# A change to a kernel

A Trainium2 kernel in raw Bass. Each change is traced through the code before it is run; then its result is given, and at the end why.

## The inputs

From the reference program:

~~~python
kernel_name = 'mk_metaformer_d1_conv_nhwc256_r4_3808c6'
~~~

The reference program's inputs, by name, type and shape:

~~~text
x: float32 [4, 32, 32, 64]
L0_conv_ln_g: float32 [64]
L0_conv_ln_b: float32 [64]
L0_conv_in_proj_w: float32 [256, 64]
L0_conv_conv_w: float32 [128, 4]
L0_conv_conv_b: float32 [128]
L0_conv_x_proj_w: float32 [36, 128]
L0_conv_dt_proj_w: float32 [128, 4]
L0_conv_dt_proj_b: float32 [128]
L0_conv_A_log: float32 [128, 16]
L0_conv_D: float32 [128]
L0_conv_out_proj_w: float32 [64, 128]
L0_conv_proj_w: float32 [64, 64]
L0_conv_proj_b: float32 [64]
L0_conv_skip_scale: float32 [1]
L0_ffn_gate_w: float32 [64, 8]
L0_ffn_gate_b: float32 [8]
L0_ffn_w1: float32 [8, 64, 256]
L0_ffn_b1: float32 [8, 256]
L0_ffn_w2: float32 [8, 256, 64]
L0_ffn_b2: float32 [8, 64]
~~~

## The kernel

This version passes the check below. Parts that the changes do not touch are left out, as marked.

~~~python
from contextlib import ExitStack
import concourse.bass as bass
from concourse import mybir
ALU = mybir.AluOpType
ACT = mybir.ActivationFunctionType
AX = mybir.AxisListType.X
F32 = mybir.dt.float32
BF16 = mybir.dt.bfloat16
I32 = mybir.dt.int32
P = 128
B, H, W, C = 4, 32, 32, 64
L = H * W
T = L // P
DI = 2 * C
N = 16
R = 4
TAPS = 4
HALF = 512
E, F = 8, 256
# ... lines 20 to 22 left out
HX = C + E
CHUNKS = [(e, k0, k1) for e in range(E) for k0, k1 in ((0, 3), (3, ET))]
BLOCKS = 2 * E
BAR = 2.0 ** 100
R_RES, R_PRB, R_ID, ROW = C, 2 * C, 2 * C + 1, 2 * C + 2
LT = 2
LW = LT * P
UNITS = [(b, 0, T) for b in range(B - 1)] + [(B - 1, 0, T - LT), (B - 1, T - LT, LT)]
V = len(UNITS)
LAST, CARRY = V - 1, V - 2
# ... lines 33 to 36 left out
        self.eng, self.sem, self.base, self.steps, self.n = eng, sem, turn * steps, steps, 0
# ... lines 38 to 44 left out
def metaformer_layer(nc, x, ln_g, ln_b, in_proj_w, conv_w, conv_b, x_proj_w, dt_proj_w, dt_proj_b, A_log,
# ... lines 46 to 50 left out
    bc_rows = nc.dram_tensor("bc_rows", (B, 2 * N, L), F32, kind="Internal").ap()
    with ExitStack() as ctx:
        def sb(name, shape, dt=F32):
            return ctx.enter_context(nc.sbuf_tensor(name, shape, dt))
        def sem(name):
            return ctx.enter_context(nc.semaphore(name))
        Bp = ctx.enter_context(nc.psum_tensor("Bp", [P, L], F32))
        Cp = ctx.enter_context(nc.psum_tensor("Cp", [P, L], F32))
        Yp = ctx.enter_context(nc.psum_tensor("Yp", [P, L], F32))
        M0 = ctx.enter_context(nc.psum_tensor("M0", [P, HALF], F32))
        M1 = ctx.enter_context(nc.psum_tensor("M1", [P, HALF], F32))
        ident = sb("ident", [P, P])
# ... lines 63 to 68 left out
        invC = sb("invC", [C, C])
# ... lines 70 to 84 left out
        pb = sb("pb", [1, C])
        last1 = sb("last1", [1, C + 1])
        gfold = sb("gfold", [C, C + 1])
        skcol = sb("skcol", [P, 1])
        cen = sb("cen", [C, C])
        sk = sb("sk", [C, C])
# ... lines 91 to 97 stand in the diff
        b1c = sb("b1c", [P, 2 * E])
        b2s = sb("b2s", [P, E, C])
# ... lines 100 to 106 left out
        pwT = sb("pwT", [C, C])
        wdt = sb("wdt", [P, P])
        PW = sb("PW", [C + 1, C])
        xs_in = sb("xs_in", [P, B, T, C])
# ... lines 111 to 121 left out
        te = sb("te", [P, L])
# ... lines 123 to 125 left out
        csb = sb("csb", [P, CSLOTS, L])
        bsb = sb("bsb", [P, CSLOTS, L])
        yt = sb("yt", [P, L])
# ... lines 129 to 135 stand in the diff
        rows_ = sb("rows_", [P, 2, T, ROW])
        ld = sb("ld", [P, T, E])
        lex = sb("lex", [P, T, E])
        oh = sb("oh", [P, E, T], BF16)
        earlier = sb("earlier", [P, E, T], BF16)
        slot = sb("slot", [P, 2, T], I32)
        hx = sb("hx", [P, LT, HX])
# ... lines 143 to 172 left out
        rows_B = [four(x) for x in (trel[:, :], tabs[:, :], ex[:, :], delta[:, 0, :])]
        rows_C = [four(x) for x in (te[:, :], u[:, 0, :], bcs[:, 0, :], bcs[:, 1, :])]
        x_first, x_rest = sem("x_first"), sem("x_rest")
        w_first, w_cols, w_dt, w_in, late_in = map(sem, "w_first w_cols w_dt w_in late_in".split())
        pool_const, pool_init, pool_ident = sem("pool_const"), sem("pool_init"), sem("pool_ident")
        taps_done = sem("taps_done")
        bc_stored = sem("bc_stored")
        b_in = [sem(f"b_in{i}") for i in range(CSLOTS)]
# ... lines 181 to 188 stand in the diff
        (f_tr, f_top, f_mx, f_xcr, f_mz, f_zr, f_silu, f_gate, f_bc, f_row, f_dt, f_am, f_abs, f_exp, f_one, f_ln, f_sq, f_less, f_high, f_pick, f_delta, f_dus, f_du) = map(sem, (
# ... lines 190 to 199 stand in the diff
            sem, "b_hx d_tr d_xT d_up d_hid d_dn d_dve d_diff d_fin d_out".split())
        e_in = [sem(f"e_in{e}") for e in range(E)]
        e_out = [sem(f"e_out{i}") for i in range(2)]
        e_zero, e_tr, e_xT, e_up, e_h0, e_h1, e_dn, e_y, e_yo, e_dve, e_diff = map(sem, (
# ... lines 204 to 210 left out
        def over(col, n):
            return col.unsqueeze(2).broadcast_to([P, col.shape[1], n])
        def last(v):
            return v == LAST
        def mixer_bank(v):
            return Cp[:, 0:HALF] if last(v) else M0[:, :]
        def turn_bank(v, q):
# ... lines 218 to 223 stand in the diff
            return slice(UNITS[v][1] * P, (UNITS[v][1] + UNITS[v][2]) * P)
        HB = [slice(0, HALF), slice(HALF, L)]
# ... lines 226 to 230 left out
        def quad(v, q):
            return max(0, min(4, UNITS[v][2] - 4 * q))
        def quads(v):
            return sum((UNITS[i][2] + 3) // 4 for i in range(v))
        def sent(v):
            return 16 + 16 * sum(UNITS[i][2] for i in range(v))
# ... lines 237 to 245 stand in the diff
            if stage == "norm":
                return (M0, M1)[q][:, :]
            return (M1 if (stage, q) == ("conv", 0) else M0)[:, :]
        block = ctx.enter_context(nc.Block())
        @block.sync
        def _(sp):
            sp.dma_start(xs_in[:, 0], x_dram[0]).then_inc(x_first, 16)
            for dst, src in ((wi[:, :, :], in_proj_w.rearrange("(h p) c -> p h c", p=P)), (cw[:, :], conv_w)):
                sp.dma_start(dst, src).then_inc(w_first, 16)
# ... lines 255 to 281 left out
            def bring_C(v, n):
                k, b, c = N * v + n, UNITS[v][0], span(v)
                if k >= CSLOTS:
                    sp.wait_ge(s_pP, k - CSLOTS + 1)
                sp.dma_start(csb[:, k % CSLOTS, c], bc_rows[b, N + n:N + n + 1, c].broadcast_to([P, c.stop - c.start])
                             ).then_inc(c_in[k % CSLOTS], 16)
            def store_residual(v):
# ... lines 289 to 298 stand in the diff
                bring_B(v, 0)
                bring_B(v, 1)
                for n in range(N):
                    bring_C(v, n)
                    if n + 2 < N:
                        bring_B(v, n + 2)
                    if n == 10 and v + 1 < B:
# ... lines 306 to 319 stand in the diff
            sp.wait_ge(b_sent, sent(LAST))
            for e in range(E):
                sp.dma_start(xe[e], slots_dram[e * CAP:(e + 1) * CAP, :].rearrange("(k p) r -> p k r", p=P)
                             ).then_inc(e_in[e], 16)
            sp.wait_ge(d_fin, 1)
            b, t0, nt = UNITS[V - 1]
            sp.dma_start(out_dram[b, :, t0:t0 + nt, :], dout[:, :, :]).then_inc(d_out, 16)
            sp.wait_ge(d_out, 16)
        @block.gpsimd
        def _(pool):
# ... lines 330 to 355 left out
            po.iota(ids[:, :, :], pattern=[[L, B], [P, T]], base=0, channel_multiplier=1).then_inc(pool_init, 1)
# ... lines 357 to 361 left out
            pool.wait_ge(w_in, 16 * 9)
            po.tensor_tensor(cen[:, :], ident[0:C, 0:C], invC[:, :], ALU.subtract).then_inc(w_cen, 1)
# ... lines 364 to 369 stand in the diff
            pool.wait_ge(n_xm, 2)
            po.tensor_tensor(squares[:, T:B * T, :], rest, rest, ALU.mult).then_inc(n_sq, 1)
# ... lines 372 to 375 left out
            po.tensor_tensor(rest, rest, over(fs[:, 5, T:B * T], C), ALU.mult).then_inc(n_z, 1)
# ... lines 377 to 398 left out
            def back(v, n):
                b, t0, nt = UNITS[v]
                if n == 13:
                    if v:
                        m = UNITS[v - 1][2]
                        pool.wait_ge(b_pos, v)
                        po.tensor_tensor(earlier[:, :, 0:m], earlier[:, :, 0:m], oh[:, :, 0:m], ALU.add).then_inc(b_acc, 1)
                    if not last(v):
                        if v >= 2:
                            pool.wait_ge(b_sent, sent(v - 1))
                        po.tensor_copy(rows(v)[:, 0:nt, R_ID:R_ID + 1].bitcast(I32),
                                       ids[:, b, t0:t0 + nt].unsqueeze(2)).then_inc(b_ids, 1)
            def scatter(v, t0, t1):
                if t0 == 0:
                    pool.wait_ge(b_sent, sent(v))
                pool.wait_ge(b_idx, v + 1)
                pool.wait_ge(b_h3, v + 1)
                pool.wait_ge(b_prb, v + 1)
                pool.wait_ge(b_ids, v + 1)
                for t in range(t0, t1):
                    po.indirect_dma_start(slots_dram[:, :], bass.IndirectOffsetOnAxis(ap=slot[:, v % 2, t:t + 1], axis=0),
                                          rows(v)[:, t, :], None, bounds_check=last_slot,
                                          oob_is_err=False).then_inc(b_sent, 16)
            last_slot = po.to_reg(E * CAP - 1)
            for v in range(LAST):
                for n in range(16):
                    if v >= 2 and n < UNITS[v - 2][2]:
                        scatter(v - 2, n, n + 1)
                    if v:
                        back(v - 1, n)
# ... lines 429 to 434 stand in the diff
                                     fill[:, :].unsqueeze(1).broadcast_to([P, E * ET, ROW])).then_inc(b_sent, 16)
            def products(p):
                k, w = N * LAST + 2 * p, slice(p % 2 * 2 * LW, (p % 2 + 1) * 2 * LW)
                buf = h[:, ring(p // 2), w]
                pool.wait_ge(qc_in[p // 2], 16)
                pool.wait_ge(s_scan, k + 2)
# ... lines 441 to 448 stand in the diff
                    po.memset(xT[C:P, :, :], 0.0).then_inc(e_zero, 1)
                    pool.wait_ge(e_zero, 1)
            back(LAST, 13)
            scatter(CARRY, 0, UNITS[CARRY][2])
            pool.wait_ge(b_res, 16 * (V - 1))
# ... lines 454 to 462 left out
        def _(act):
# ... lines 464 to 466 left out
            def front(f, n):
# ... lines 468 to 491 left out
                if f == 1 and n == 2:
                    act.wait_ge(w1_zero, 1)
                    act.wait_ge(pool_const, 1)
                    ac.activation(w1s[C:HX, :, :], ident[C:HX, C:HX].unsqueeze(2).broadcast_to([E, E, F]), ACT.Copy,
                                  scale=BAR, bias=-BAR).then_inc(bars, 1)
# ... lines 497 to 513 left out
                if n in (11, 12):
                    q = n - 11
                    act.wait_ge(f_mz, 2 * f + q + 1)
                    if f >= 2:
                        act.wait_ge(b_yg, f - 1)
                    ac.activation(at_half(sz, f, q), M0[:, :], ACT.Copy).then_inc(f_zr, 1)
                if n == 12 and f == B - 1:
# ... lines 521 to 530 stand in the diff
                    act.wait_ge(s_scan, k - 2)
                ac.activation(dA[:, k % 3, c], at(delta, UNITS[v][0])[:, c], ACT.Exp, scale=aneg[:, n:n + 1]).then_inc(s_dA, 1)
            def decay_last(n):
                q = n // 4
                if q < 3:
                    act.wait_ge(s_scan, N * LAST - 2 + q)
                else:
                    act.wait_ge(s_scan, N * LAST + 4)
                ac.activation(dA[:, ring(q), n % 4 * LW:(n % 4 + 1) * LW], at(delta, B - 1)[:, span(LAST)], ACT.Exp,
                              scale=aneg[:, n:n + 1]).then_inc(s_dA, 1)
            def carry(n):
                k = N * CARRY + n
                act.wait_ge(s_scan, k + 1)
                ac.activation(hl[:, n:n + 1], h[:, k % 3, span(CARRY).stop - 1:span(CARRY).stop], ACT.Copy).then_inc(s_hl, 1)
            def inverse_root(o, nt):
                ac.activation(bs[:, o + 1, 0:nt], bs[:, o, 0:nt], ACT.Ln, scale=1.0 / C, bias=eps5[:, 0:1])
                act.drain()
                return ac.activation(bs[:, o + 2, 0:nt], bs[:, o + 1, 0:nt], ACT.Exp, scale=-0.5)
            def back(v, n):
# ... lines 550 to 589 stand in the diff
            ac.activation(squares[:, 0:T, :], fz[:, 0], ACT.Square).then_inc(n_sq, 1)
            act.wait_ge(n_var, 1)
# ... lines 592 to 594 left out
            ac.activation(fs[:, 5, 0:T], fs[:, 3, 0:T], ACT.Exp, scale=-0.5).then_inc(n_rstd, 1)
            ac.preload_act_table(ACT.Silu)
            act.wait_ge(conv_tr, 1)
# ... lines 598 to 627 left out
            act.wait_ge(w_tr, 1)
            ac.activation(pwT[:, :], M0[0:C, 0:C], ACT.Copy)
            ac.activation(b1c[:, :], M0[:, C:C + 2 * E], ACT.Copy).then_inc(w_ev, 1)
            act.drain()
            ac.activation(aneg[:, :], aneg[:, :], ACT.Copy, scale=-1.0)
            act.drain()
# ... lines 634 to 641 stand in the diff
                ac.activation(fs[:, 5, T:B * T], fs[:, 3, T:B * T], ACT.Exp, scale=-0.5).then_inc(n_root, 1)
            for v in range(LAST):
                act.wait_ge(f_delta, UNITS[v][0] + 1)
# ... lines 645 to 648 left out
                for n in range(16):
                    if n + 2 < 16:
# ... lines 651 to 661 stand in the diff
            carry(N - 1)
            for n in range(8, 12):
                decay_last(n)
            back(CARRY, 2)
# ... lines 666 to 672 stand in the diff
                act.wait_ge(e_tr, i + 1)
                if e >= 2:
                    act.wait_ge(e_up, 2 * (i - 3))
                ac.activation(xT[0:C, e % 2, k0 * P:k1 * P], Bp[0:C, 0:(k1 - k0) * P], ACT.Copy).then_inc(e_xT, 1)
            def hidden(i):
# ... lines 678 to 682 left out
                ac.activation(h0[:, e % 2, c], Cp[:, 0:w], ACT.Relu, bias=b1c[:, 2 * e:2 * e + 1]).then_inc(e_h0, 1)
# ... lines 684 to 686 left out
            def dense_hidden(j):
                act.wait_ge(d_up, j + 1)
                if j >= 2:
# ... lines 690 to 696 stand in the diff
                if i + 1 < len(CHUNKS):
                    channels(i + 1)
                hidden(i)
                if i == 3:
                    act.wait_ge(d_tr, 1)
                    ac.activation(hxT[0:HX, :], Yp[0:HX, HALF:HALF + LW], ACT.Copy).then_inc(d_xT, 1)
# ... lines 703 to 707 left out
        def _(pe):
            te_ = nc.tensor
            idn = ident[:, :]
# ... lines 711 to 713 left out
            def front(f, n):
                if n == 0:
# ... lines 716 to 722 stand in the diff
                        for t in range(4):
                            ins = te_.transpose(bank(f, "norm", q)[0:C, t * P:(t + 1) * P], fz[:, f, 4 * q + t, :],
                                                idn)
                        ins.then_inc(f_tr, 1)
                if n in (2, 4):
# ... lines 728 to 731 left out
                    dst = bank(f, "conv", q)
# ... lines 733 to 750 left out
                if n in (10, 11):
                    q = n - 10
                    if q == 0:
                        pe.wait_ge(f_am, 2 * f)
                    else:
# ... lines 756 to 761 stand in the diff
                    pe.wait_ge(b_yg, v)
                    pe.wait_ge(f_silu, b + 1)
                    for c in pieces(v):
                        te_.matmul(Yp[:, c], diagD[:, :], u[:, b % 2, c], start=True, stop=False,
                                   skip_group_check=True)
                pe.wait_ge(s_pP, k + 1)
                for c in pieces(v):
                    ins = te_.matmul(Yp[:, c], idn, prod[:, k % 4, c], start=False, stop=(n == 15),
                                     skip_group_check=True)
                ins.then_inc(s_sum, 1)
            def back(v, n):
                b, t0, nt = UNITS[v]
# ... lines 774 to 781 stand in the diff
                                   stop=False, skip_group_check=True)
                    pe.wait_ge(b_yg, v + 1)
                    for t in range(nt):
                        tok = (t0 + t) * P
                        ins = te_.matmul(mixer_bank(v)[:, t * C:(t + 1) * C], yt[:, tok:tok + P], woT[:, :], start=False,
                                         stop=(t == nt - 1), skip_group_check=True)
                    ins.then_inc(b_op, 1)
                if n in (4, 5) and quad(v, n - 4):
                    q = n - 4
                    if q == 0:
                        pe.wait_ge(b_n2, v + 1)
                    elif v < CARRY:
                        pe.wait_ge(b_n2T, quads(v) + 1)
# ... lines 795 to 840 stand in the diff
                                         oh[:, :, t:t + 1].broadcast_to([P, E, nt - 1 - t]), start=False,
                                         stop=(v == 0 and t == nt - 2), skip_group_check=True)
# ... lines 843 to 886 left out
            te_.transpose(M0[:, C:C + 2 * E], b1r[:, :], ident[0:2 * E, 0:2 * E]).then_inc(w_tr, 1)
            pe.wait_ge(w_fold, 1)
            pe.wait_ge(w_ev, 1)
# ... lines 890 to 897 stand in the diff
                        front(v + 1, n)
# ... lines 899 to 902 left out
                    if n == 0 and v:
# ... lines 904 to 909 stand in the diff
                e, k0, k1 = CHUNKS[i]
# ... lines 911 to 913 left out
                else:
                    pe.wait_ge(s_scan, N * V)
# ... lines 916 to 918 left out
            def up(i):
                e, k0, k1 = CHUNKS[i]
                pe.wait_ge(e_xT, i + 1)
                for k in range(2):
                    if i:
                        pe.wait_ge((e_h0, e_h1)[k], i)
                    else:
                        pe.wait_ge(s_mul, N * V)
                    te_.matmul(Cp[:, k * HALF:k * HALF + (k1 - k0) * P], w1s[:, e, k * P:(k + 1) * P],
                               xT[:, e % 2, k0 * P:k1 * P], start=True, stop=True).then_inc(e_up, 1)
            def down(e):
                pe.wait_ge(e_h0, 2 * e + 2)
# ... lines 931 to 964 left out
            def add_pair(p):
                k, c = N * LAST + 2 * p, span(LAST)
                if p == 0:
                    pe.wait_ge(b_yg, LAST)
                    te_.matmul(Yp[:, c], diagD[:, :], u[:, UNITS[LAST][0] % 2, c], start=True, stop=False,
                               skip_group_check=True)
                pe.wait_ge(s_pP, k + 2)
                for i in range(2):
                    ins = te_.matmul(Yp[:, c], idn, h[:, ring(p // 2), (p % 2 * 2 + i) * LW:(p % 2 * 2 + i + 1) * LW],
                                     start=False, stop=(p == 7 and i == 1), skip_group_check=True)
                ins.then_inc(s_sum, 2)
# ... lines 976 to 978 left out
            add_pair(1)
            back(CARRY, 4)
# ... lines 981 to 998 stand in the diff
            pe.wait_ge(bars, 1)
# ... lines 1000 to 1020 left out
        def _(dve):
            ve = nc.vector
            X = mybir.AxisListType.X
# ... lines 1024 to 1040 left out
            def scan_last(n):
                k, q, w = N * LAST + n, n // 4, slice(n % 4 * LW, (n % 4 + 1) * LW)
                if n % 4 == 0:
                    if q < 3:
                        dve.wait_ge(s_pP, N * LAST - 2 + q)
                    else:
                        dve.wait_ge(s_sum, N * LAST + 4)
                    dve.wait_ge(s_mul, k + 4)
                dve.wait_ge(s_hl, max(n + 1, N - 2 + min(q, 2)))
                dve.wait_ge(s_dA, k + 1)
                ve.tensor_tensor_scan(h[:, ring(q), w], dA[:, ring(q), w], Bp[:, w], hl[:, n:n + 1], ALU.mult,
                                      ALU.add).then_inc(s_scan, 1)
# ... lines 1053 to 1063 left out
            def back(v, n):
                b, t0, nt = UNITS[v]
                c = span(v)
                if n == 0:
# ... lines 1068 to 1091 stand in the diff
                    link(ve.tensor_tensor(work(1, nt), work(0, nt), over(bs[:, 12, 0:nt], E), ALU.mult))
                    link(ve.tensor_tensor(work(2, nt), work(1, nt), gb[:, :].unsqueeze(1).broadcast_to([P, nt, E]), ALU.add))
                    link(ve.tensor_reduce(bs[:, 20, 0:nt], work(2, nt), X, ALU.max))
# ... lines 1095 to 1101 stand in the diff
                    link(ve.tensor_reduce(bs[:, 21, 0:nt], work(4, nt), X, ALU.max))
                    link.end()
                    if v:
                        dve.wait_ge(b_acc, v)
                    ve.tensor_tensor(oh[:, :, 0:nt].rearrange("p e t -> p t e"), work(4, nt),
# ... lines 1107 to 1115 stand in the diff
                    if last(v):
                        ve.reciprocal(bs[:, 19, 0:nt], bs[:, 22, 0:nt])
# ... lines 1118 to 1124 stand in the diff
                        link(ve.tensor_scalar(bs[:, 24, 0:nt], column(0, nt), float(CAP), None, ALU.is_lt))
                        ve.tensor_tensor(bs[:, 23, 0:nt], bs[:, 24, 0:nt], bs[:, 19, 0:nt], ALU.mult).then_inc(b_idx, 1)
# ... lines 1127 to 1131 left out
                    ve.tensor_tensor(slot[:, v % 2, 0:nt], column(1, nt), bs[:, 24, 0:nt], ALU.add).then_inc(b_idx, 1)
# ... lines 1133 to 1197 left out
            back(CARRY, 0)
            scan_last(2)
# ... lines 1200 to 1225 stand in the diff
                link = Chain(dve, e_dve, e, 4)
                y, cl, ok, diff = (ye[:, i] for i in range(4))
                dve.wait_ge(e_dn, e + 1)
                ve.tensor_tensor(y, tiles(Bp[:, HALF:HALF + ET * C], C, ET),
                                 b2s[:, e, :].unsqueeze(1).broadcast_to([P, ET, C]), ALU.add).then_inc(e_y, 1)
                dve.wait_ge(e_y, e + 1)
                link(ve.tensor_tensor(y, y, xe[e][:, :, R_PRB:R_PRB + 1].broadcast_to([P, ET, C]), ALU.mult))
                ve.tensor_tensor(diff, y, y, ALU.subtract).then_inc(e_diff, 1)
# ... lines 1234 to 1243 left out
            link = Chain(dve, d_dve, 0, 4)
# ... lines 1245 to 1281 left out
~~~

## The check

Each version is built for the chip and then run in the instruction-level simulator with its race detector on. The run must end, and the outputs must be finite and agree with the reference within bounds. A version can fail by a data race, a semaphore race, a deadlock, NaN or inf, wrong values, a read of memory that it has not written, or a refusal by the build. The simulator fills memory that was never written with NaN and refuses most reads of bytes that still belong to an earlier tile.

## Change 1, to the kernel above

~~~diff
--- before.py
+++ after.py
@@ -91,7 +91,10 @@
         diagD = sb("diagD", [P, P])
         gw = sb("gw", [C, E])
         gb = sb("gb", [P, E])
-        ggw = sb("ggw", [C, E])
+        cgw = sb("cgw", [C, C + E])
+        PWT = sb("PWT", [C, C + 1])
+        PWc = sb("PWc", [C + 1, C + E])
+        xrT = sb("xrT", [C, L])
         w1s = sb("w1s", [P, E, F])
         w2s = sb("w2s", [P, E, 2, C])
         b1r = sb("b1r", [2 * E, P])
@@ -129,7 +132,7 @@
         yt_free = yt
         bs = sb("bs", [P, 25, T])
         sq = sb("sq", [P, T, C])
-        cg = sb("cg", [P, T, C])
+        cg = sb("cg", [P, T, C + E])
         hl = sb("hl", [P, N])
         n2 = sb("n2", [P, T, C + 1])
         bT = sb("bT", [C + 1, L])
@@ -181,8 +184,8 @@
         c_in = [sem(f"c_in{i}") for i in range(CSLOTS)]
         qb_in = [sem(f"qb_in{i}") for i in range(4)]
         qc_in = [sem(f"qc_in{i}") for i in range(4)]
-        conv_tr, conv_ev, w_cen, w_fold, w_tr, w_ev, w_mm, w_ready = map(
-            sem, "conv_tr conv_ev w_cen w_fold w_tr w_ev w_mm w_ready".split())
+        conv_tr, conv_ev, w_cen, w_fold, w_tr, w_ev, w_mm, w_ready, w_mc, w_center = map(
+            sem, "conv_tr conv_ev w_cen w_fold w_tr w_ev w_mm w_ready w_mc w_center".split())
         dt_tr, dt_ev, dt_mm, dt_ready, g_half, g_rel, g_raw = map(
             sem, "dt_tr dt_ev dt_mm dt_ready g_half g_rel g_raw".split())
         n_sum, n_xm, n_sq, n_var, n_rstd, n_root, n_z = map(sem, "n_sum n_xm n_sq n_var n_rstd n_root n_z".split())
@@ -190,10 +193,10 @@
              "f_tr f_top f_mx f_xcr f_mz f_zr f_silu f_gate f_bc f_row "
              "f_dt f_am f_abs f_exp f_one f_ln f_sq f_less f_high f_pick f_delta f_dus f_du").split())
         s_mul, s_dA, s_scan, s_pP, s_sum, s_hl = map(sem, "s_mul s_dA s_scan s_pP s_sum s_hl".split())
-        (b_yg, b_op, b_sq, b_var, b_rs, b_n2, b_tr, b_n2T, b_pr, b_t1, b_tr3, b_h3T, b_lg, b_cg, b_var3, b_rs3,
+        (b_yg, b_op, b_sq, b_rs, b_n2, b_tr, b_n2T, b_pr, b_t1, b_xt, b_xr, b_lg, b_cg, b_rs3,
          b_lgt, b_h3, b_ld, b_ex, b_oh, b_base, b_acc, b_pos, b_prb, b_ids, b_idx, b_dve, b_dve2, b_dve3, b_res,
          b_sent) = map(sem, (
-             "b_yg b_op b_sq b_var b_rs b_n2 b_tr b_n2T b_pr b_t1 b_tr3 b_h3T b_lg b_cg b_var3 b_rs3 "
+             "b_yg b_op b_sq b_rs b_n2 b_tr b_n2T b_pr b_t1 b_xt b_xr b_lg b_cg b_rs3 "
              "b_lgt b_h3 b_ld b_ex b_oh b_base b_acc b_pos b_prb b_ids b_idx b_dve b_dve2 b_dve3 b_res b_sent").split())
         fill_done, w1_zero, bars = sem("fill_done"), sem("w1_zero"), sem("bars")
         b_hx, d_tr, d_xT, d_up, d_hid, d_dn, d_dve, d_diff, d_fin, d_out = map(
@@ -218,6 +221,10 @@
             if last(v):
                 return Yp[:, 0:HALF]
             return (M1, M0 if v == CARRY else M1)[q][:, :]
+        def proj_bank(v):
+            if last(v):
+                return Cp[:, 0:HALF]
+            return (M0 if v == CARRY else M1)[:, :]
         def ring(q):
             return (N * LAST - 3 + q) % 3
         def span(v):
@@ -237,9 +244,10 @@
         def rows(v):
             return rows_[:, v % 2]
         def work(i, nt):
-            return M0[:, i * T * E:i * T * E + nt * E].rearrange("p (t e) -> p t e", e=E)
+            return M1[:, i * T * E:i * T * E + nt * E].rearrange("p (t e) -> p t e", e=E)
         def column(i, nt):
-            return M0[:, 6 * T * E + i * T:6 * T * E + i * T + nt]
+            return M1[:, 6 * T * E + i * T:6 * T * E + i * T + nt]
+        RANK = slice(6 * T * E + 2 * T, 7 * T * E + 2 * T)
         def tiles(psum, n, k=T):
             return psum.rearrange("p (t c) -> p t c", t=k)[:, :, 0:n]
         def bank(f, stage, q):
@@ -289,10 +297,10 @@
                 b, t0, nt = UNITS[v]
                 sp.wait_ge(b_t1, v + 1)
                 sp.dma_start(out_dram[b, :, t0:t0 + nt, :], rows(v)[:, 0:nt, R_RES:R_RES + C]).then_inc(b_res, 16)
-            def bring_four(q):
+            def bring_four(q, which):
                 b, c = UNITS[LAST][0], span(LAST)
-                for dst, sems, r in ((rows_B[q], qb_in, 4 * q), (rows_C[q], qc_in, N + 4 * q)):
-                    sp.dma_start(dst, bc_rows[b, r:r + 4, c].unsqueeze(0).broadcast_to([P, 4, LW])).then_inc(sems[q], 16)
+                dst, sems, r = ((rows_B[q], qb_in, 4 * q), (rows_C[q], qc_in, N + 4 * q))[which]
+                sp.dma_start(dst, bc_rows[b, r:r + 4, c].unsqueeze(0).broadcast_to([P, 4, LW])).then_inc(sems[q], 16)
             store_rows(0)
             for v in range(LAST):
                 sp.wait_ge(bc_stored, 16 * (UNITS[v][0] + 1))
@@ -306,14 +314,17 @@
                         store_rows(v + 1)
                     if v == 0 and n == 13:
                         late()
-                    if n == 11 and v:
+                    if n == 13 and v:
                         store_residual(v - 1)
-                    if v == CARRY and n == 2:
+                    if v == CARRY and n == 4:
                         sp.wait_ge(f_du, B)
                         sp.wait_ge(s_dA, N * CARRY)
                         sp.wait_ge(s_sum, N * (CARRY - 1) + 1)
-                    if v == CARRY and 2 <= n < 6:
-                        bring_four(n - 2)
+                    if v == CARRY and n in (4, 7, 10, 13):
+                        bring_four((n - 4) // 6, (n - 4) // 3 % 2)
+            for q in (2, 3):
+                bring_four(q, 0)
+                bring_four(q, 1)
             store_residual(CARRY)
             sp.wait_ge(s_pP, N * LAST)
             sp.wait_ge(s_mul, N * LAST)
@@ -364,6 +375,7 @@
             po.tensor_tensor(gfold[:, 0:C], ident[0:C, 0:C], gcol[:, :].broadcast_to([C, C]), ALU.mult)
             po.tensor_copy(gfold[:, C:C + 1], bcol[:, :])
             po.tensor_tensor(diagD[:, :], ident[:, :], Dcol[:, :].broadcast_to([P, P]), ALU.mult)
+            po.tensor_tensor(cgw[:, 0:C], ident[0:C, 0:C], invC[:, :], ALU.subtract)
             pool.wait_ge(w_cen, 1)
             po.tensor_tensor(sk[:, :], cen[:, :], skcol[0:C, :].broadcast_to([C, C]), ALU.mult).then_inc(w_fold, 1)
             rest = fz[:, 1:B].rearrange("p b t c -> p (b t) c")
@@ -429,6 +441,8 @@
                     if v + 1 < B:
                         front(v + 1, n)
                     scan(v, n)
+                    if v == CARRY and n == 15:
+                        scatter(CARRY - 1, 0, 1)
                     if v == 0 and n == 1:
                         pool.wait_ge(fill_done, 2)
                         po.dma_start(slots_dram.rearrange("(k p) r -> p k r", p=P),
@@ -441,8 +455,9 @@
                 po.tensor_tensor(buf, buf, rows_C[p // 2].rearrange("p n l -> p (n l)")[:, w], ALU.mult).then_inc(s_pP, 2)
             back(CARRY, 13)
             for p in range(N // 2):
-                scatter(CARRY - 1, p, p + 1)
                 products(p)
+                if p < 7:
+                    scatter(CARRY - 1, p + 1, p + 2)
                 if p == 0:
                     pool.wait_ge(s_sum, N * LAST)
                     pool.wait_ge(s_pP, N * LAST + 2)
@@ -521,10 +536,13 @@
                     act.drain()
                     ac.activation(at(sz, f), at(sz, f), ACT.Silu).then_inc(f_gate, 1)
                     act_set()
-                if n == 15:
-                    act.wait_ge(f_dus, f)
-                    act.wait_ge(s_mul, N * f)
-                    ac.activation(Cp[:, :], te[:, :], ACT.Copy).then_inc(f_du, 1)
+            def next_drive(f):
+                act.wait_ge(f_dus, f)
+                act.wait_ge(s_mul, N * f)
+                ac.activation(Cp[:, :], te[:, :], ACT.Copy).then_inc(f_du, 1)
+            def x_columns(b, q):
+                act.wait_ge(b_xt, 2 * b + q + 1)
+                ac.activation(xrT[:, HB[q]], M0[0:C, :], ACT.Copy).then_inc(b_xr, 1)
             def decay(v, n):
                 k, c = N * v + n, span(v)
                 if k >= 3:
@@ -550,40 +568,46 @@
                 nt = UNITS[v][2]
                 if n == 2:
                     act.wait_ge(b_op, v + 1)
-                    ac.activation(sq[:, 0:nt, :], tiles(mixer_bank(v)[:, 0:nt * C], C, nt), ACT.Square).then_inc(b_sq, 1)
+                    for t in range(nt):
+                        ins = ac.activation(sq[:, t, :], mixer_bank(v)[:, t * C:(t + 1) * C], ACT.Square,
+                                            accum_out=bs[:, 0, t:t + 1])
+                    ins.then_inc(b_sq, 1)
                 if n == 3:
-                    act.wait_ge(b_var, v + 1)
+                    act.wait_ge(b_sq, v + 1)
                     inverse_root(0, nt).then_inc(b_rs, 1)
                 if n in (5, 6) and quad(v, n - 5):
                     q, w = n - 5, quad(v, n - 5) * P
                     act.wait_ge(b_tr, quads(v) + q + 1)
                     ac.activation(bT[:, q * HALF:q * HALF + w], turn_bank(v, q)[0:C + 1, 0:w], ACT.Copy).then_inc(b_n2T, 1)
-                if n in (8, 9) and quad(v, n - 8):
-                    q, w = n - 8, quad(v, n - 8) * P
-                    act.wait_ge(b_tr3, quads(v) + q + 1)
-                    ac.activation(bT[0:C, q * HALF:q * HALF + w], turn_bank(v, q)[0:C, 0:w], ACT.Copy).then_inc(b_h3T, 1)
-                if n in (10, 11) and quad(v, n - 10):
-                    q, m = n - 10, quad(v, n - 10)
+                if n in (7, 9) and quad(v, (n - 7) // 2):
+                    q, m = (n - 7) // 2, quad(v, (n - 7) // 2)
                     act.wait_ge(b_lg, quads(v) + q + 1)
-                    src = tiles(turn_bank(v, q)[:, 0:m * C], C, m)
-                    ac.activation(sq[:, 4 * q:4 * q + m, :], src, ACT.Square)
+                    src = tiles(turn_bank(v, q)[:, 0:m * (C + E)], C + E, m)
+                    for t in range(m):
+                        ac.activation(sq[:, 4 * q + t, :], src[:, t, 0:C], ACT.Square, accum_out=bs[:, 10, 4 * q + t:4 * q + t + 1])
                     ac.activation(cg[:, 4 * q:4 * q + m, :], src, ACT.Copy).then_inc(b_cg, 1)
-                if n == 13:
-                    act.wait_ge(b_var3, v + 1)
+                if n == 10:
+                    act.wait_ge(b_cg, quads(v + 1))
                     inverse_root(10, nt).then_inc(b_rs3, 1)
-                if n == 14:
+                if n == 11:
+                    if v < CARRY:
+                        act.wait_ge(b_t1, v + 1)
+                    if last(v):
+                        act.wait_ge(b_idx, v)
+                    ac.activation(work(0, nt), cg[:, 0:nt, C:C + E], ACT.Copy).then_inc(b_lgt, 1)
+                if n == 12:
                     act.wait_ge(b_ld, v + 1)
                     ac.activation(lex[:, 0:nt, :], ld[:, 0:nt, :], ACT.Exp).then_inc(b_ex, 1)
-                if n == 15 and not last(v):
+                if n == 13 and not last(v):
                     act.wait_ge(b_oh, v + 1)
                     ac.activation(bs[:, 23, 0:nt], bs[:, 21, 0:nt], ACT.Copy, scale=-float(CAP),
                                   bias=float(E * CAP)).then_inc(b_base, 1)
-                if n == (15 if v == CARRY else 13) and not last(v):
+                if n == 13 and not last(v):
                     act.drain()
                     if v >= 2:
                         act.wait_ge(b_sent, sent(v - 1))
                     for t in range(nt):
-                        ins = ac.activation(rows(v)[:, t, 0:C], cg[:, t, :], ACT.Copy, scale=bs[:, 12, t:t + 1])
+                        ins = ac.activation(rows(v)[:, t, 0:C], cg[:, t, 0:C], ACT.Copy, scale=bs[:, 12, t:t + 1])
                     ins.then_inc(b_h3, 1)
             act_set()
             act.wait_ge(n_xm, 1)
@@ -634,8 +658,11 @@
             def other_roots():
                 act.wait_ge(w_mm, 1)
                 ac.activation(woT[:, :], M0[:, 128:192], ACT.Copy)
-                ac.activation(ggw[:, :], M0[0:C, 192:192 + E], ACT.Copy)
-                ac.activation(PW[:, :], M0[0:C + 1, 256:256 + C], ACT.Copy).then_inc(w_ready, 1)
+                ac.activation(cgw[:, C:C + E], M0[0:C, 192:192 + E], ACT.Copy)
+                ac.activation(PW[:, :], M0[0:C + 1, 256:256 + C], ACT.Copy)
+                ac.activation(PWT[:, :], M0[0:C, 320:320 + C + 1], ACT.Copy).then_inc(w_ready, 1)
+                act.wait_ge(w_mc, 1)
+                ac.activation(PWc[:, :], M0[0:C + 1, 392:392 + C + E], ACT.Copy).then_inc(w_center, 1)
                 act.wait_ge(n_var, 2)
                 ac.activation(fs[:, 3, T:B * T], fs[:, 2, T:B * T], ACT.Ln, scale=(1.0 + LN_EPS) / C, bias=in_eps[:, :])
                 act.drain()
@@ -651,11 +678,15 @@
                         decay(v, n + 2)
                     if v == CARRY and n:
                         carry(n - 1)
-                    if v and n < 8:
+                    if v and n < 7:
                         back(v - 1, n)
                     if v + 1 < B:
                         front(v + 1, n)
-                    if v and n >= 8:
+                    if n in (14, 15):
+                        x_columns(UNITS[v][0], n - 14)
+                    if v + 1 < B and n == 15:
+                        next_drive(v + 1)
+                    if v and n >= 7:
                         back(v - 1, n)
             for n in range(8):
                 decay_last(n)
@@ -666,7 +697,7 @@
             back(CARRY, 3)
             for n in range(12, N):
                 decay_last(n)
-            for n in (5, 6, 8, 9, 10, 11, 13, 14, 15):
+            for n in (5, 6, 7, 9, 10, 11, 12, 13):
                 back(CARRY, n)
             def channels(i):
                 e, k0, k1 = CHUNKS[i]
@@ -690,7 +721,7 @@
                     act.wait_ge(d_dn, j - 1)
                 ac.activation(hid[:, j % 2, :], Yp[:, j % 2 * HALF:j % 2 * HALF + LW], ACT.Relu,
                               bias=b1c[:, j:j + 1]).then_inc(d_hid, 1)
-            for n in (2, 3, 5, 8, 10, 13, 14):
+            for n in (2, 3, 5, 7, 10, 11, 12):
                 back(LAST, n)
             channels(0)
             for i in range(len(CHUNKS)):
@@ -716,7 +747,7 @@
                     pe.wait_ge(n_z, 2)
                     pe.wait_ge(f_row, 2 * f)
                     if f >= 2:
-                        pe.wait_ge(f_zr, 2 * f - 2)
+                        pe.wait_ge(b_xr, 2 * f - 2)
                     if f >= 3:
                         pe.wait_ge(b_idx, f - 2)
                     for q in range(2):
@@ -756,6 +787,17 @@
                         pe.wait_ge(f_zr, 2 * f - 1)
                     te_.matmul(bank(f, "gate", q), wzT[:, :], xnT[0:C, f % 3, 3 + q * HALF:3 + (q + 1) * HALF], start=True,
                                stop=True).then_inc(f_mz, 1)
+            def x_turn(b, q):
+                if q == 0:
+                    if b + 1 < B:
+                        pe.wait_ge(f_zr, 2 * b + 2)
+                    else:
+                        pe.wait_ge(b_n2, b)
+                else:
+                    pe.wait_ge(b_xr, 2 * b + 1)
+                for t in range(4):
+                    ins = te_.transpose(M0[0:C, t * P:(t + 1) * P], xs_in[:, b, 4 * q + t, :], idn)
+                ins.then_inc(b_xt, 1)
             def add_state(v, n):
                 k, b = N * v + n, UNITS[v][0]
                 if n == 0:
@@ -774,8 +816,8 @@
                 if n == 1:
                     if last(v):
                         pe.wait_ge(s_mul, N * LAST)
-                    elif v:
-                        pe.wait_ge(b_idx, v)
+                    else:
+                        pe.wait_ge(b_xr, 2 * v + 2)
                     for t in range(nt):
                         tok = 3 + (t0 + t) * P
                         te_.matmul(mixer_bank(v)[:, t * C:(t + 1) * C], xnT[0:C, b % 3, tok:tok + P], sk[:, :], start=(t == 0),
@@ -795,46 +837,26 @@
                     for t in range(quad(v, q)):
                         ins = te_.transpose(turn_bank(v, q)[0:C + 1, t * P:(t + 1) * P], n2[:, 4 * q + t, :], idn)
                     ins.then_inc(b_tr, 1)
-                if n == 6:
-                    if v < CARRY:
-                        pe.wait_ge(b_n2T, quads(v + 1))
-                    for t in range(nt):
-                        if v >= CARRY and t % 4 == 0:
-                            pe.wait_ge(b_n2T, quads(v) + t // 4 + 1)
-                        ins = te_.matmul(turn_bank(v, 0)[:, t * C:(t + 1) * C], bT[:, t * P:(t + 1) * P], PW[:, :], start=True, stop=True)
-                    ins.then_inc(b_pr, 1)
-                if n in (8, 9) and quad(v, n - 8):
-                    q = n - 8
-                    if q == 0:
-                        pe.wait_ge(b_t1, v + 1)
-                    elif v < CARRY:
-                        pe.wait_ge(b_h3T, quads(v) + 1)
-                    for t in range(quad(v, q)):
-                        ins = te_.transpose(turn_bank(v, q)[0:C, t * P:(t + 1) * P], rows(v)[:, 4 * q + t, R_RES:R_RES + C], idn)
-                    ins.then_inc(b_tr3, 1)
-                if n in (10, 11) and quad(v, n - 10):
-                    q = n - 10
-                    pe.wait_ge(b_h3T, quads(v + 1) if v < CARRY else quads(v) + q + 1)
+                if n in (6, 8) and quad(v, n // 2 - 3):
+                    q, m = n // 2 - 3, quad(v, n // 2 - 3)
+                    pe.wait_ge(b_n2T, quads(v + 1) if v < CARRY else quads(v) + q + 1)
                     if q == 1 and v < CARRY:
                         pe.wait_ge(b_cg, quads(v) + 1)
-                    for t in range(quad(v, q)):
-                        ins = te_.matmul(turn_bank(v, q)[:, t * C:(t + 1) * C], bT[0:C, (4 * q + t) * P:(4 * q + t + 1) * P],
-                                         cen[:, :], start=True, stop=True)
+                    for t in range(m):
+                        tok, dst = (4 * q + t) * P, turn_bank(v, q)[:, t * (C + E):(t + 1) * (C + E)]
+                        te_.matmul(dst, xrT[:, t0 * P + tok:t0 * P + tok + P], cgw[:, :], start=(t == 0), stop=False,
+                                   skip_group_check=True)
+                        ins = te_.matmul(dst, bT[:, tok:tok + P], PWc[:, :], start=False, stop=(t == m - 1),
+                                         skip_group_check=True)
                     ins.then_inc(b_lg, 1)
-                if n == 12:
-                    if v + 2 < B:
-                        pe.wait_ge(f_zr, 2 * (v + 2))
-                    if v == CARRY:
-                        pe.wait_ge(b_cg, quads(v + 1))
-                    if last(v):
-                        pe.wait_ge(b_idx, v)
+                if n == 9:
+                    pe.wait_ge(b_cg, quads(v + 1))
                     for t in range(nt):
-                        ins = te_.matmul(M0[:, t * E:(t + 1) * E], bT[0:C, t * P:(t + 1) * P], ggw[:, :], start=True,
-                                         stop=True)
-                    ins.then_inc(b_lgt, 1)
-                if n == 15:
+                        ins = te_.matmul(proj_bank(v)[:, t * C:(t + 1) * C], bT[:, t * P:(t + 1) * P], PW[:, :], start=True, stop=True)
+                    ins.then_inc(b_pr, 1)
+                if n == 13:
                     pe.wait_ge(b_oh, v + 1)
-                    rank = M1[:, T * E:2 * T * E].rearrange("p (e t) -> p e t", e=E)
+                    rank = M1[:, RANK].rearrange("p (e t) -> p e t", e=E)
                     te_.matmul(rank[:, :, 0:nt], tri[:, :], oh[:, :, 0:nt], start=True, stop=False, skip_group_check=True)
                     for t in range(nt - 1):
                         ins = te_.matmul(rank[:, :, t + 1:nt], ones[:, :],
@@ -890,8 +912,12 @@
             te_.matmul(M0[:, 128:192], wo[:, :], cen[:, :], start=True, stop=True)
             te_.matmul(M0[0:C, 192:192 + E], cen[:, :], gw[:, :], start=True, stop=True)
             te_.matmul(M0[0:C + 1, 256:256 + C], gfold[:, :], pwT[:, :], start=True, stop=False)
-            te_.matmul(M0[0:C + 1, 256:256 + C], last1[:, :], pb[:, :], start=False, stop=True).then_inc(w_mm, 1)
+            te_.matmul(M0[0:C + 1, 256:256 + C], last1[:, :], pb[:, :], start=False, stop=True)
+            te_.matmul(M0[0:C, 320:320 + C + 1], pwT[:, :], gfold[:, :], start=True, stop=False)
+            te_.matmul(M0[0:C, 320:320 + C + 1], pb[:, :], last1[:, :], start=False, stop=True).then_inc(w_mm, 1)
             pe.wait_ge(w_ready, 1)
+            te_.matmul(M0[0:C + 1, 392:392 + C + E], PWT[:, :], cgw[:, :], start=True, stop=True).then_inc(w_mc, 1)
+            pe.wait_ge(w_center, 1)
             for v in range(LAST):
                 for n in range(16):
                     if v + 1 < B:
@@ -904,6 +930,8 @@
                         add_state(v - 1, 15)
                     if v:
                         back(v - 1, n)
+                    if n in (13, 14):
+                        x_turn(UNITS[v][0], n - 13)
                     if n:
                         add_state(v, n - 1)
             def turn(i):
@@ -981,18 +1009,15 @@
             back(CARRY, 5)
             add_pair(2)
             back(CARRY, 6)
+            back(CARRY, 8)
             add_pair(3)
-            back(CARRY, 8)
+            add_pair(4)
             back(CARRY, 9)
-            add_pair(4)
-            back(CARRY, 10)
-            back(CARRY, 11)
             add_pair(5)
-            back(CARRY, 12)
+            back(CARRY, 13)
             add_pair(6)
             add_pair(7)
-            back(CARRY, 15)
-            for n in (1, 4, 6, 8, 10, 12, 15):
+            for n in (1, 4, 6, 9, 13):
                 back(LAST, n)
             pe.wait_ge(e_zero, 1)
             pe.wait_ge(late_in, 16 * 4)
@@ -1068,24 +1093,18 @@
                     dve.wait_ge(s_sum, 16 * v + 16)
                     dve.wait_ge(f_gate, b + 1)
                     ve.tensor_tensor(yt[:, c], Yp[:, c], sz[:, b % 2, c], ALU.mult).then_inc(b_yg, 1)
-                if n == 2:
-                    dve.wait_ge(b_sq, v + 1)
-                    ve.reduce_sum(bs[:, 0, 0:nt], sq[:, 0:nt, :], X).then_inc(b_var, 1)
                 if n == 3:
                     dve.wait_ge(b_rs, v + 1)
                     ve.tensor_tensor(n2[:, 0:nt, 0:C], tiles(mixer_bank(v)[:, 0:nt * C], C, nt), over(bs[:, 2, 0:nt], C),
                                      ALU.mult).then_inc(b_n2, 1)
-                if n == 7:
+                if n == 10:
                     dve.wait_ge(b_pr, v + 1)
                     if v >= 2:
                         dve.wait_ge(b_sent, sent(v - 1))
                         dve.wait_ge(b_res, 16 * (v - 1))
-                    ve.tensor_tensor(rows(v)[:, 0:nt, R_RES:R_RES + C], tiles(turn_bank(v, 0)[:, 0:nt * C], C, nt),
+                    ve.tensor_tensor(rows(v)[:, 0:nt, R_RES:R_RES + C], tiles(proj_bank(v)[:, 0:nt * C], C, nt),
                                      xs_in[:, b, t0:t0 + nt, :], ALU.add).then_inc(b_t1, 1)
-                if n == 12:
-                    dve.wait_ge(b_cg, quads(v + 1))
-                    ve.reduce_sum(bs[:, 10, 0:nt], sq[:, 0:nt, :], X).then_inc(b_var3, 1)
-                if n == 13:
+                if n == 11:
                     link = Chain(dve, b_dve, v, 3)
                     dve.wait_ge(b_lgt, v + 1)
                     dve.wait_ge(b_rs3, v + 1)
@@ -1095,7 +1114,7 @@
                     link.end()
                     ve.tensor_tensor(work(3, nt), work(2, nt), over(bs[:, 20, 0:nt], E), ALU.is_equal)
                     ve.tensor_tensor(ld[:, 0:nt, :], work(2, nt), over(bs[:, 20, 0:nt], E), ALU.subtract).then_inc(b_ld, 1)
-                if n == 14:
+                if n == 12:
                     link = Chain(dve, b_dve2, v, 2)
                     dve.wait_ge(b_ld, v + 1)
                     link(ve.tensor_tensor(work(4, nt), work(3, nt), revc[:, 0:nt, :], ALU.mult))
@@ -1107,9 +1126,9 @@
                                      over(bs[:, 21, 0:nt], E), ALU.is_equal).then_inc(b_oh, 1)
                     if last(v):
                         ve.tensor_tensor(hx[:, :, C:HX], work(4, nt), over(bs[:, 21, 0:nt], E), ALU.is_equal)
-                        ve.tensor_tensor(hx[:, :, 0:C], cg[:, 0:nt, :], over(bs[:, 12, 0:nt], C),
+                        ve.tensor_tensor(hx[:, :, 0:C], cg[:, 0:nt, 0:C], over(bs[:, 12, 0:nt], C),
                                          ALU.mult).then_inc(b_hx, 1)
-                if n == 15:
+                if n == 14:
                     link = Chain(dve, b_dve3, v, 5)
                     dve.wait_ge(b_ex, v + 1)
                     link(ve.reduce_sum(bs[:, 22, 0:nt], lex[:, 0:nt, :], X))
@@ -1118,7 +1137,7 @@
                     else:
                         ve.reciprocal(rows(v)[:, 0:nt, R_PRB:R_PRB + 1], bs[:, 22, 0:nt].unsqueeze(2)).then_inc(b_prb, 1)
                     dve.wait_ge(b_pos, v + 1)
-                    link(ve.tensor_tensor(work(5, nt), M1[:, T * E:2 * T * E].rearrange("p (e t) -> p t e", e=E)[:, 0:nt],
+                    link(ve.tensor_tensor(work(5, nt), M1[:, RANK].rearrange("p (e t) -> p t e", e=E)[:, 0:nt],
                                           oh[:, :, 0:nt].rearrange("p e t -> p t e"), ALU.mult))
                     link(ve.reduce_sum(column(0, nt), work(5, nt), X))
                     if last(v):
@@ -1200,26 +1219,23 @@
             scan_last(3)
             drive_four(1)
             scan_last(4)
-            back(CARRY, 2)
             scan_last(5)
+            scan_last(6)
             back(CARRY, 3)
-            scan_last(6)
             scan_last(7)
             drive_four(2)
-            scan_last(8)
-            scan_last(9)
-            back(CARRY, 7)
-            scan_last(10)
-            scan_last(11)
+            for n in range(8, 12):
+                scan_last(n)
             drive_four(3)
-            for n in range(12, N):
-                scan_last(n)
+            scan_last(12)
+            scan_last(13)
+            back(CARRY, 11)
+            scan_last(14)
             back(CARRY, 12)
-            back(CARRY, 13)
+            scan_last(15)
+            back(CARRY, 10)
             back(CARRY, 14)
-            back(LAST, 0)
-            back(CARRY, 15)
-            for n in (2, 3, 7, 12, 13, 14, 15):
+            for n in (0, 3, 11, 12, 10, 14):
                 back(LAST, n)
             dve.wait_ge(late_in, 16 * 4)
             for e in range(E):
~~~

### Trace

1. Hunks in order.
- SBUF: `ggw` becomes `cgw` [64,72]; `PWT`, `PWc`, `xrT` are new; `cg` widens to C+E.
- Semaphores: `w_mc`, `w_center`, `b_xt`, `b_xr` are new; `b_var`, `b_var3`, `b_tr3`, `b_h3T` go.
- `proj_bank`: Cp for LAST, M0 for CARRY, else M1.
- `work` and `column` move from M0 to M1; `RANK` is a slice of M1.
- sync: `bring_four` is split by `which` and re-timed, and `store_residual` moves to n == 13.
- gpsimd: writes `cgw[:, 0:C]`; scatter(CARRY-1) shifts by one.
- scalar: `next_drive`, `x_columns`, squares with `accum_out`, logits copied to work(0), back stages renumbered.
- tensor: `x_turn` on M0, fused centred projection at n 6 and 8, projection at 9, rank at 13, preamble products.
- vector: two sums removed, stages now 0, 3, 10, 11, 12, 14, tail reordered.

2. Constants. UNITS are (0,0,8), (1,0,8), (2,0,8), (3,0,6), (3,6,2), so V=5, CARRY=3, LAST=4. quads(v) is 0, 2, 4, 6, 8 and quads(5)=9. quad(3,1)=2 and quad(4,1)=0. bring_four at n = 4, 7, 10, 13 gives (0,0), (0,1), (1,0), (1,1); then q = 2, 3 follow. Every block of four arrives once.

3. Does the M1 layout fit? work(5) ends at 384, column(0) is 384:392, column(1) is 392:400, RANK is 400:464. All lie below 512 with no byte overlap. They do now share one bank, which the later steps must respect.

4. Preamble. M0 columns 320:385 and 392:464 are disjoint and inside the bank. Each group starts after the previous one has finished, so clearing bits loses nothing. `PWT` is copied before `w_ready`, the product waits `w_ready` and increments `w_mc`, and ACT copies `PWc` after `w_mc`. The loop waits `w_center`. ACT increments `w_ready` before waiting `w_mc`, so there is no cycle. Pool writes `cgw[:, 0:C]` before the `w_fold` increment that PE waits for.

5. Fused projection, v=0, q=0: t=0 uses start=True, which clears the bank bits and writes 0:72, and the PWc matmul adds. At t=1 the first matmul has start=False over clear bits and overwrites 72:144, then the second adds. Four tiles use 288 columns. Algebra: (x + n2·PW)·[cen | cen·gw] equals x·cgw + n2·(PW·cgw), which is what PWc holds. The values hold.

6. `xrT` lifetime. x_columns(b) fills it at n=14, 15 after `b_xt` 2b+1 and 2b+2. PE back(v,1) waits `b_xr, 2 * v + 2`, which comes before n=6. The next refill is at n=14 of the following trip, after ACT has waited both `b_lg` counts. For LAST the columns are t0*P = 768 onward, still batch 3. x_turn(3,0) waits `b_n2` 3, after the mixer read of back(2). No overlap is found.

7. M1 across units. front(3)'s norm at v=2 waits `b_idx` 1, so unit 0's column reads are over. ACT's write of work(0) waits `b_t1` for v<3, clearing DVE's read of the projection in M1. For CARRY the projection is in M0. For LAST ACT waits `b_idx` 4. Unit to unit, M1 looks ordered.

8. Within a unit, may PE write rank while DVE still reads work? PE n=13 has only `pe.wait_ge(b_oh, v + 1)`, then writes `M1[:, RANK]`. DVE n=12 increments `b_oh` on the `oh` compare, its last read of work(4) for v=0..3. It next touches M1 after `b_pos`. For those four units the bank changes hands cleanly.

9. LAST, v=4, is different. After the `b_oh` instruction DVE issues `ve.tensor_tensor(hx[:, :, C:HX], work(4, nt), over(bs[:, 21, 0:nt], E), ALU.is_equal)`. work(4) is M1[:, 256:272]. PE's back(LAST,13) is released by `b_oh` = 5, raised by the previous DVE instruction, and writes M1[:, 400:464] in all partitions. Nothing stands between that wait and the first rank matmul. Before the change work(4) was in M0 and rank in M1, so the same `b_oh` sufficed.

10. Does another wait close it? PE's list is (1, 4, 6, 9, 13). The 9 stage waits `b_cg`, long before, and `b_hx` is not waited in n=13. The hx read follows the `b_oh` increment at once, while PE starts at that increment, so they are likely to be simultaneous too. The bytes differ, but the Trainium skill's PSUM page says two engines on one bank × quadrant collide even at disjoint columns, and that guarding must be by bank. The finding is an unordered PE write against a DVE read of bank M1.

11. Cp for LAST: the projection now goes into Cp[:, 0:HALF] and is read by DVE at back(LAST,10), which the tail places after 11 and 12. PE's up(0) writes Cp[:, 0:384] after `e_xT` 1 and `pe.wait_ge(s_mul, N * V)`. Neither names `b_t1` of LAST; the xe DMA depends on `b_sent, sent(LAST)`, which covers scatters through CARRY only. Formerly this read was of Yp. Part of turn(0) is left out, so this remains a possible second unordered pair.

12. Deadlock in the tail? DVE runs CARRY 11, 12, 10, 14. ACT's work(0) for CARRY needs no `b_t1`; stage 12 waits `b_ld`, and PE's 9 waits `b_cg` 8. PE add_pair(5) before back(CARRY,13) needs products of p=5, which need scans 10 and 11, issued before DVE's back(CARRY,11). Pair 7 needs scan 15, issued before DVE waits for rank in 14. LAST runs 0, 3, 11, 12, 10, 14, each input produced by preceding stages. No cycle appears.

13. Forecast. The M1 collision in step 9 exists on every schedule as a missing order, and comes before the possible Cp one of step 11. Both are the same kind. Values and progress otherwise look sound, so the race detector is expected to stop the run at the last unit's rank matmul against the hx compare. The doubt is only whether an accidental hidden order or byte-granular detection lets it by.

Verdict before the run: it fails with a data race (chance of passing: 12 in 100).

### Result

The version failed with a data race.

~~~text
PsumBankConflict: PSUM bank conflict (core 0): PE WRITE(M1) and the earlier DVE READ(M1) both use PSUM bank 7, partitions 0-31, and nothing orders them: the earlier instruction is DVE instruction #260 and engine PE is only synchronized with DVE instructions through #259.
Prior Instruction I-3630 : DVE TensorTensor out=[dt.float32@hx_set+64:[[144, 128], [72, 2], [1, 8]]] in=[dt.float32@M1_set+256:[[512, 128], [1, 16]], dt.float32@bs_set+168:[[200, 128], [1, 2], [0, 8]]] op=AluOpType.is_equal 
Current Instruction I-2500 :  PE Matmult wait:S[b_oh]>=5 out=[dt.float32@M1_set+400:[[512, 128], [8, 8], [1, 2]]] in=[dt.bfloat16@oh_set:[[64, 128], [8, 8], [1, 2]], dt.bfloat16@tri_set:[[128, 128], [1, 128]]] start_tensor_calc=True stop_tensor_calc=False tile_size=(128, 128) tile_position=(0, 0) 
~~~

## Trying a fix

Step 9 found it: DVE #260 is the hx compare reading M1+256, while b_oh>=5 covers only #259 before PE writes M1+400. Waiting for b_hx, raised by the next DVE instruction, supplies the order. Step 11's likely Cp pair gets a b_t1 wait.

~~~diff
--- before.py
+++ after.py
@@ -857,4 +857,6 @@
                 if n == 13:
                     pe.wait_ge(b_oh, v + 1)
+                    if last(v):
+                        pe.wait_ge(b_hx, 1)
                     rank = M1[:, RANK].rearrange("p (e t) -> p e t", e=E)
                     te_.matmul(rank[:, :, 0:nt], tri[:, :], oh[:, :, 0:nt], start=True, stop=False, skip_group_check=True)
@@ -953,4 +955,5 @@
                     else:
                         pe.wait_ge(s_mul, N * V)
+                        pe.wait_ge(b_t1, V)
                     te_.matmul(Cp[:, k * HALF:k * HALF + (k1 - k0) * P], w1s[:, e, k * P:(k + 1) * P],
                                xT[:, e % 2, k0 * P:k1 * P], start=True, stop=True).then_inc(e_up, 1)
~~~

Both hx instructions need nothing from the rank matmul, and b_t1 reaches 5 after stage 9, which PE issues before up(0). Neither wait should therefore close a cycle. They order the M1 read before rank and the Cp read before up(0). The remaining risk is a further bank conflict in the left-out expert and dense lines. Chance of passing: 80 in 100.

The patched version passed the check.

The pass confirms that the `b_hx` wait closes the reported M1 conflict; the patched version was not run on a chip. "covers only #259" should read: through #259. The wait also covers the second hx instruction, which reads no PSUM, so it orders slightly more than the conflict needs. An increment on the hx compare itself would be narrower; no run tried it. The `b_t1` hunk guesses at left-out lines of `turn`, and no run tested it alone.

## Why change 1 failed

The deciding rule is in the message and in the Trainium skill's PSUM page: guard by bank × quadrant, not by address. Separate banks for the workspace and the rank protected these lines before the change. On a chip, the completed `oh` compare releases PE, and the hx read is the next DVE instruction, so overlap is possible. The skill gives `PSUM_COLLISION`, status 1004 and wrong data for colliding reads. Chip behaviour here: not run.

The trace in hindsight. Steps 9 and 10 decided it. One wording in step 9 is false: PE "writes M1[:, 400:464]". With nt = 2, the first rank matmul writes 8 groups of 2 columns, the last being columns 456 and 457, so 16 columns are touched.

The possible second fault, in step 11, rests partly on left-out lines of `turn`. No message names it. The patched version adds `pe.wait_ge(b_t1, V)` before the first `Cp` write of `up(0)`, which orders that write after the read whether or not a left-out line already did. The result settles the doubt about byte-granular detection: the message names the bank and a range of partitions, and it reports disjoint columns as a conflict.

To carry over. When a change moves scratch into a PSUM bank and quadrant that another engine also reads or writes, check that the semaphore releasing that engine is raised no earlier than by the last access there that must come first, including reads of other columns in a last-unit branch. A later compute instruction of the same engine may raise it, as `b_hx` does here.
